# A change to a kernel

A Trainium2 kernel in Tile for eight cores. Each change is traced through the code before it is run; then its result is given, and at the end why.

## The inputs

From the reference program:

~~~python
kernel_name = 'mk_flamingo_gated_d1_seqx_r4_226f30'
~~~

The reference program's inputs, by name, type and shape, before any split over the cores:

~~~text
x: bfloat16 [4, 512, 256]
ctx_1024: bfloat16 [4, 512, 256]
fside_BxSx3_0: bfloat16 [4, 512, 3]
g_xattn: bfloat16 [1]
g_ffn: bfloat16 [1]
L0_xattn_Wq: bfloat16 [256, 256]
L0_xattn_bq: bfloat16 [256]
L0_xattn_Wk: bfloat16 [256, 256]
L0_xattn_bk: bfloat16 [256]
L0_xattn_Wv: bfloat16 [256, 256]
L0_xattn_bv: bfloat16 [256]
L0_xattn_Wo: bfloat16 [256, 256]
L0_xattn_bo: bfloat16 [256]
L0_xattn_dist_emb: bfloat16 [33, 16]
L0_ffn_gate_w: bfloat16 [16, 256]
L0_ffn_w1: bfloat16 [16, 256, 128]
L0_ffn_w3: bfloat16 [16, 256, 128]
L0_ffn_w2: bfloat16 [16, 128, 256]
~~~

## The kernel

This version passes the check below.

~~~python
import concourse.bass as bass
import concourse.tile as tile
from concourse import mybir
from concourse.masks import make_identity
BF = mybir.dt.bfloat16
F32 = mybir.dt.float32
ACT = mybir.ActivationFunctionType
OP = mybir.AluOpType
AXL = mybir.AxisListType
I32 = mybir.dt.int32
U16 = mybir.dt.uint16
ET = mybir.EngineType
AX = ("core_a", "core_b")
TBASE = 2178
BINS = [(5.0 * b / 32) ** 2 for b in range(33)]
def input_shard_spec():
    return {
        "x": (AX, "hbm", None),
        "ctx_1024": (AX, None, None),
        "fside_BxSx3_0": (AX, None, None),
    }
def kernel(tc, ins, outs):
    nc = tc.nc
    x_d, ctx_d, pos_d = ins["x"][0], ins["ctx_1024"][0], ins["fside_BxSx3_0"][0]
    emb_d = ins["L0_xattn_dist_emb"]
    out_d = outs[0]
    PE, V, S, G = nc.tensor, nc.vector, nc.scalar, nc.gpsimd
    with tc.sbuf_pool(name="c", bufs=1) as cp, \
         tc.sbuf_pool(name="w", bufs=2) as wk, \
         tc.psum_pool(name="big", bufs=2) as pb, \
         tc.psum_pool(name="sml", bufs=2) as ps, \
         tc.psum_pool(name="acc", bufs=2) as pa, \
         tc.manual_schedule():
        def T(shape, dt=BF, name=None):
            return cp.tile(shape, dt, name=name)
        def PS(dt=F32, name="p"):
            return ps.tile([128, 512], dt, tag="s", name=name)
        def PA(dt=F32, name="p"):
            return pa.tile([128, 512], dt, tag="a", name=name)
        xt = T([128, 2, 256], name="xt")
        cx = T([128, 4, 256], name="cx")
        wts = {n: T([128, 2, 256], name=n) for n in ("Wq", "Wk", "Wv", "Wo")}
        bcol = {n: T([128, 2], name=n) for n in ("bk", "bq", "bv")}
        bo = T([1, 256], name="bo")
        em = T([128, 33, 16], name="em")
        bkr = T([1, 256], name="bkr")
        posk = T([128, 4, 3], name="posk")
        gts = T([128, 2], name="gts")
        gw = T([16, 256], name="gw")
        w1 = T([128, 16, 2, 128], name="w1")
        w3 = T([128, 16, 2, 128], name="w3")
        w2 = T([128, 16, 256], name="w2")
        def ldw(eng, n):
            eng.dma_start(out=wts[n][:], in_=ins["L0_xattn_" + n].rearrange("(o p) n -> p o n", p=128))
        nc.scalar.dma_start(out=xt[:], in_=x_d.rearrange("(t p) d -> p t d", p=128))
        ldw(nc.scalar, "Wk")
        pid = nc.sync.partition_id()
        half = pid % 2
        cv = ctx_d.rearrange("(t p) d -> p t d", p=128)
        nc.sync.dma_start(out=cx[:, 0:2], in_=cv[:, bass.ds(half * 2, 2)])
        ldw(nc.sync, "Wq")
        nc.sync.dma_start(out=cx[:, 2:4], in_=cv[:, bass.ds(2 - half * 2, 2)])
        pv = pos_d.rearrange("(t p) c -> p t c", p=128)
        nc.sync.dma_start(out=posk[:, 0:2], in_=pv[:, bass.ds(half * 2, 2)])
        nc.sync.dma_start(out=posk[:, 2:4], in_=pv[:, bass.ds(2 - half * 2, 2)])
        ldw(nc.sync, "Wv")
        ldw(nc.sync, "Wo")
        nc.sync.dma_start(out=gts[:, 0:1], in_=ins["g_xattn"][:].partition_broadcast(128))
        nc.sync.dma_start(out=gts[:, 1:2], in_=ins["g_ffn"][:].partition_broadcast(128))
        nc.sync.dma_start(out=bkr[:], in_=ins["L0_xattn_bk"].rearrange("(o p) -> o p", o=1))
        nc.sync.dma_start(out=bo[:], in_=ins["L0_xattn_bo"].rearrange("(o p) -> o p", o=1))
        nc.sync.dma_start(out=gw[:], in_=ins["L0_ffn_gate_w"][:, :])
        for c in range(2):
            e = slice(c * 8, c * 8 + 8)
            nc.sync.dma_start(out=w1[:, e], in_=ins["L0_ffn_w1"][e].rearrange("e (p o) i -> p e o i", o=2))
            nc.sync.dma_start(out=w3[:, e], in_=ins["L0_ffn_w3"][e].rearrange("e (p o) i -> p e o i", o=2))
            nc.sync.dma_start(out=w2[:, e], in_=ins["L0_ffn_w2"][e].rearrange("e i h -> i e h"))
        wz = T([128, 256], name="wz")
        V.memset(wz[:], 0.0)
        ones = T([1, 128], name="ones")
        V.memset(ones[:], 1.0)
        mhalf = T([128, 2], F32, name="mhalf")
        V.memset(mhalf[:], -0.5)
        idf = T([128, 128], F32, name="idf")
        make_identity(nc, idf[:])
        idb = T([128, 128], name="idb")
        V.tensor_copy(idb[:], idf[:])
        VA = T([128, 4, 16, 17], name="VA")
        G.memset(VA[:, :, :, 16:17], 1.0)
        hmask = T([128, 4], F32, name="hmask")
        V.tensor_reduce(hmask[:], idf[:].rearrange("p (c h d) -> p h c d", c=2, d=16), AXL.XY, OP.add)
        M4 = T([128, 4, 128], name="M4")
        for n in ("bk", "bq", "bv"):
            nc.gpsimd.dma_start(out=bcol[n][:], in_=ins["L0_xattn_" + n].rearrange("(o p) -> p o", p=128))
        nc.gpsimd.dma_start(out=em[:], in_=emb_d[:, :].partition_broadcast(128))
        G.tensor_copy(M4[:], hmask[:].unsqueeze(2).to_broadcast([128, 4, 128]))
        atw = T([1, 1], F32, name="atw")
        S.activation(atw[:], ones[0:1, 0:1], ACT.Exp)
        warm = pb.tile([128, 2, 512], F32, tag="b", name="warm")
        def heat(n, dst=None):
            for _ in range(n):
                PE.matmul(warm[:, 0, 0:256] if dst is None else dst, wz[:, 0:128], wz[:], start=True, stop=True)
        heat(16)
        st = T([128, 2, 6], F32, name="st")
        mv1 = T([128, 2, 2], F32, name="mv1")
        rs1 = T([128, 2], F32, name="rs1")
        def ln1(t):
            V.bn_stats(st[:, t, :], xt[:, t, :])
            V.bn_aggr(mv1[:, t, :], st[:, t, :])
            V.tensor_scalar(rs1[:, t:t + 1], mv1[:, t, 1:2], 1e-5, None, OP.add)
            G.tensor_tensor(rs1[:, t:t + 1], rs1[:, t:t + 1], mhalf[:, 0:1], OP.pow)
        ln1(0)
        ln1(1)
        pk9 = T([128, 4, 9], name="pk9")
        pq9 = T([128, 2, 9], name="pq9")
        G.memset(pk9[:, :, 6:9], 1.0)
        G.memset(pq9[:, :, 3:6], 1.0)
        thr = T([128, 34], F32, name="thr")
        G.iota(thr[:], [[1, 34]], base=0, channel_multiplier=0, allow_small_or_imprecise_dtypes=True)
        G.tensor_tensor(thr[:], thr[:], thr[:], OP.mult)
        G.tensor_scalar(thr[:], thr[:], 25.0 / 1024, None, OP.mult)
        G.memset(thr[:, 33:34], 3e38)
        sx = T([128, 2, 2, 16], F32, name="sx")
        G.memset(sx[:], -60.0)
        VAg = T([128, 2, 16, 17], name="VAg")
        G.memset(VAg[:], 1.0)
        gl = T([128, 6], F32, name="gl")
        G.memset(gl[:], 0.0)
        oneb = T([128, 1], name="oneb")
        G.memset(oneb[:], 1.0)
        onec = T([128, 1], F32, name="onec")
        G.memset(onec[:], 1.0)
        psq = T([128, 4, 3], F32, name="psq")
        n2 = T([128, 4], F32, name="n2")
        def pos_rows():
            G.tensor_tensor(psq[:], posk[:, :, 0:3], posk[:, :, 0:3], OP.mult)
            G.tensor_tensor(n2[:], psq[:, :, 0], psq[:, :, 1], OP.add)
            G.tensor_tensor(n2[:], n2[:], psq[:, :, 2], OP.add)
            G.tensor_scalar(n2[:], n2[:], 1.0 - 2.0 ** -18, None, OP.mult)
            G.tensor_copy(pk9[:, :, 0:3], posk[:, :, 0:3])
            G.tensor_scalar(pq9[:, :, 0:3], posk[:, 0:2, 0:3], -2.0, None, OP.mult)
            for i in range(3):
                G.tensor_copy(pk9[:, :, 3 + i], n2[:])
                if i < 2:
                    G.tensor_tensor(n2[:], n2[:], pk9[:, :, 3 + i], OP.subtract)
            G.tensor_copy(pq9[:, :, 6:9], pk9[:, 0:2, 3:6])
        pos_rows()
        xh = T([128, 2, 256], name="xh")
        cT = T([128, 2, 512], name="cT")
        KT = T([128, 2, 512], name="KT")
        xT = T([128, 2, 256], name="xT")
        qs = T([128, 2, 256], name="qs")
        Qe = T([128, 2, 4, 256], name="Qe")
        bqf = T([128, 2], F32, name="bqf")
        tpc, kps, tpxs, qps, vps = {}, {}, {}, {}, {}
        def ctx_T_pe(hb):
            tp = tpc[hb] = PS(BF, "tpc") if hb == 0 else PA(BF, "tpc")
            for o in range(2):
                for k in range(2):
                    PE.transpose(tp[:, o * 256 + k * 128:o * 256 + (k + 1) * 128],
                                 cx[:, hb * 2 + k, o * 128:(o + 1) * 128], idb[:])
        def ctx_T_ev(hb):
            (V.tensor_copy if hb == 0 else S.copy)(cT[:, :, hb * 256:(hb + 1) * 256], tpc[hb][:].rearrange("p (o k) -> p o k", o=2))
        def k_pe(hb):
            kp = kps[hb] = PA(F32, "kp") if hb == 0 else PS(F32, "kp")
            for f in range(2):
                for o in range(2):
                    PE.matmul(kp[:, f * 256:(f + 1) * 256], wts["Wk"][:, o, f * 128:(f + 1) * 128],
                              cT[:, o, hb * 256:(hb + 1) * 256],
                              start=(f == 0 and o == 0), stop=(o == 1), skip_group_check=True)
        def k_ev(hb):
            ks = slice(hb * 256, (hb + 1) * 256)
            for f in range(2):
                src = kps[hb][:, f * 256:(f + 1) * 256]
                if hb == 0:
                    S.activation(KT[:, f, ks], src, ACT.Identity, bias=bcol["bk"][:, f:f + 1])
                else:
                    V.tensor_scalar(KT[:, f, ks], src, bkf[:, f:f + 1], None, OP.add)
        def xh_dve(t):
            V.tensor_scalar(xh[:, t, :], xt[:, t, :], mv1[:, t, 0:1], rs1[:, t:t + 1], OP.subtract, OP.mult)
        def x_T_pe(t):
            tp = tpxs[t] = PS(BF, "tpx")
            for o in range(2):
                PE.transpose(tp[:, o * 128:(o + 1) * 128], xh[:, t, o * 128:(o + 1) * 128], idb[:])
        def x_T_ev(t):
            V.tensor_copy(xT[:, :, t * 128:(t + 1) * 128], tpxs[t][:, 0:256].rearrange("p (o q) -> p o q", o=2))
        def q_pe(t):
            qp = qps[t] = PS(F32, "qp")
            for f in range(2):
                for o in range(2):
                    PE.matmul(qp[:, f * 128:(f + 1) * 128], wts["Wq"][:, o, f * 128:(f + 1) * 128],
                              xT[:, o, t * 128:(t + 1) * 128],
                              start=(f == 0 and o == 0), stop=(o == 1), skip_group_check=True)
        def q_ev(t, f):
            q = slice(t * 128, (t + 1) * 128)
            V.tensor_scalar(qs[:, f, q], qps[t][:, f * 128:(f + 1) * 128], bqf[:, f:f + 1], 0.25, OP.add, OP.mult)
            (G if t else V).tensor_tensor(Qe[:, f, :, q], qs[:, f, q].unsqueeze(1).to_broadcast([128, 4, 128]), M4[:], OP.mult)
        def v_pe(kb):
            vp = vps[kb] = PS(F32, "vp")
            for o in range(2):
                PE.matmul(vp[:, 0:256], cT[:, o, kb * 128:(kb + 1) * 128], wts["Wv"][:, o, :], start=(o == 0), stop=(o == 1))
        def v_ev(kb):
            V.tensor_copy(VA[:, kb, :, 0:16], vps[kb][:, 0:256].rearrange("p (h d) -> p h d", d=16))
        xh_dve(0)
        ctx_T_pe(0)
        ctx_T_ev(0)
        x_T_pe(0)
        x_T_ev(0)
        bkf = T([128, 2], F32, name="bkf")
        V.tensor_copy(bqf[:], bcol["bq"][:])
        f0 = T([128, 16], F32, name="f0")
        f0b = T([128, 16], name="f0b")
        Fd = T([128, 16, 128], name="Fd")
        k_pe(0)
        k_ev(0)
        q_pe(0)
        q_ev(0, 0)
        xh_dve(1)
        heat(1)
        ctx_T_pe(1)
        G.tensor_sub(f0[:], em[:, 0, :], em[:, 32, :])
        S.activation(f0b[:], f0[:], ACT.Exp)
        G.affine_select(Fd[:], f0b[:].unsqueeze(2).to_broadcast([128, 16, 128]), [[0, 16], [1, 128]],
                        OP.is_equal, 1.0, base=0, channel_multiplier=-1)
        pT = T([9, 6, 128], name="pT")
        cand = [T([128, 2, 2, 128], name="cand%d" % i) for i in range(2)]
        cnt = T([128, 2, 2], F32, name="cnt")
        ncand = T([1, 2], F32, name="ncand")
        ncandi = T([1, 3], I32, name="ncandi")
        nps = {}
        def near_T():
            tp = ps.tile([128, 1024], BF, tag="s", name="tpn")
            for i in range(6):
                src = pk9[:, i, :] if i < 4 else pq9[:, i - 4, :]
                PE.transpose(tp[0:9, i * 128:(i + 1) * 128], src, idb[:])
            V.tensor_copy(pT[:].rearrange("p a q -> p (a q)"), tp[0:9, 0:768])
        def near_d2(i):
            np_ = nps[i] = PS(F32, "nd")
            for k in range(2):
                PE.matmul(np_[:, k * 256:(k + 1) * 256], pT[:, i * 2 + k, :], pT[:, 4:6, :].rearrange("p a q -> p (a q)"),
                          start=(k == 0), stop=True, skip_group_check=True)
        def near_c(i):
            for qb in range(2):
                V.tensor_scalar(cand[i][:, :, qb, :], nps[i][:].rearrange("p (k a q) -> p k a q", k=2, a=2)[:, :, qb, :],
                                25.0, None, OP.is_lt, OP.add, accum_out=cnt[:, i, qb:qb + 1])
        def near_n():
            tp = PS(F32, "nn")
            PE.matmul(tp[0:1, 0:4], onec[:], cnt[:].rearrange("p i a -> p (i a)"), start=True, stop=True)
            V.tensor_copy(ncand[:], tp[0:1, 0:2])
            V.scalar_tensor_tensor(ncand[:], ncand[:], -128.0, tp[0:1, 2:4], OP.add, OP.add)
            V.tensor_scalar(ncandi[:, 0:2], ncand[:], 0.0, None, OP.max)
            V.scalar_tensor_tensor(ncandi[:, 2:3], ncand[:, 0:1], 0.0, ncand[:, 1:2], OP.max, OP.add)
        ex2 = T([128, 2, 2, 16], F32, name="ex2")
        def near_fix(qb):
            q = slice(qb * 128, (qb + 1) * 128)
            V.tensor_tensor(cand[0][:, qb, qb, :], cand[0][:, qb, qb, :], idb[:], OP.subtract)
            gp = PS(F32, "gp")
            for kb in range(4):
                c = cand[kb // 2][:, kb % 2, qb, :]
                for o in range(2):
                    PE.matmul(gp[:, o * 128:(o + 1) * 128], cx[:, kb, o * 128:(o + 1) * 128], c,
                              start=(kb == 0 and o == 0), stop=False, skip_group_check=True)
                PE.matmul(gp[:, 256:259], c, posk[:, kb, :], start=False, stop=(kb == 3), skip_group_check=True)
                PE.matmul(gp[:, 259:260], c, oneb[:], start=False, stop=(kb == 3), skip_group_check=True)
            pg = wk.tile([128, 4], F32, name="pg", bufs=1)
            V.tensor_copy(pg[:], gp[:, 256:260])
            cg = wk.tile([128, 2, 128], BF, name="cg", bufs=1)
            V.tensor_copy(cg[:].rearrange("p o q -> p (o q)"), gp[:, 0:256])
            kv = PS(F32, "kv")
            PE.matmul(kv[:, 0:256], ones[:], bkr[:], start=True, stop=False, skip_group_check=True)
            for o in range(2):
                PE.matmul(kv[:, 0:256], cg[:, o, :], wts["Wk"][:, o, :], start=False, stop=(o == 1), skip_group_check=True)
            for o in range(2):
                PE.matmul(kv[:, 256:512], cg[:, o, :], wts["Wv"][:, o, :], start=False, stop=(o == 1), skip_group_check=True)
            qr = PS(BF, "qr")
            for f in range(2):
                PE.transpose(qr[:, f * 128:(f + 1) * 128], qs[:, f, q], idb[:])
            kr = wk.tile([128, 256], BF, name="kr", bufs=1)
            V.tensor_copy(kr[:], kv[:, 0:256])
            V.tensor_copy(VAg[:, qb, :, 0:16], kv[:, 256:512].rearrange("p (h d) -> p h d", d=16))
            pr = wk.tile([128, 16, 16], F32, name="pr", bufs=1)
            V.tensor_tensor(pr[:].rearrange("p h d -> p (h d)"), kr[:], qr[:, 0:256], OP.mult)
            V.tensor_reduce(sx[:, qb, 1, :], pr[:], AXL.X, OP.add)
            G.tensor_scalar(gl[:, 4 + qb:5 + qb], pg[:, 3:4], 1.5, -1000.0, OP.is_gt, OP.mult)
            far = wk.tile([128, 1], F32, name="far", bufs=1)
            G.tensor_scalar(far[:], pg[:, 3:4], 0.5, 1e30, OP.is_lt, OP.mult)
            df = wk.tile([128, 3], F32, name="df", bufs=1)
            G.tensor_tensor(df[:], pg[:, 0:3], posk[:, qb, 0:3], OP.subtract)
            dd = wk.tile([128, 1], F32, name="dd", bufs=1)
            dq = wk.tile([128, 3], F32, name="dq", bufs=1)
            G.tensor_tensor(dq[:], df[:], df[:], OP.mult)
            G.tensor_tensor(dd[:], dq[:, 0:1], dq[:, 1:2], OP.add)
            G.tensor_tensor(dd[:], dd[:], dq[:, 2:3], OP.add)
            G.tensor_tensor(dd[:], dd[:], far[:], OP.add)
            ge = wk.tile([128, 34], F32, name="ge", bufs=1)
            G.tensor_scalar(ge[:], thr[:], dd[:], None, OP.is_le)
            oh = wk.tile([128, 33], F32, name="oh", bufs=1)
            G.tensor_tensor(oh[:], ge[:, 0:33], ge[:, 1:34], OP.subtract)
            eo = wk.tile([128, 33, 16], F32, name="eo", bufs=1)
            G.tensor_tensor(eo[:], em[:], oh[:].unsqueeze(2).to_broadcast([128, 33, 16]), OP.mult)
            n = 33
            while n > 1:
                m = n // 2
                G.tensor_tensor(eo[:, 0:m], eo[:, 0:m], eo[:, n - m:n], OP.add)
                n -= m
            G.tensor_copy(sx[:, qb, 0, :], eo[:, 0, :])
            G.tensor_tensor(sx[:, qb, 0, :], sx[:, qb, 0, :], em[:, 32, :], OP.subtract)
            G.tensor_tensor(sx[:, qb, 0, :], sx[:, qb, 0, :], sx[:, qb, 1, :], OP.add)
        ld = lambda i: nc.values_load(ncandi[0:1, i:i + 1], engines=[ET.PE, ET.DVE, ET.Pool], min_val=0, max_val=1 << 18)
        regs = {}
        def near_ld():
            regs[2] = ld(2)
        def near_if():
            with tc.If(regs[2] > 0):
                for qb in range(2):
                    with tc.If(ld(qb) > 0):
                        near_fix(qb)
        cor = T([128, 2, 16, 17], F32, name="cor")
        lim = T([128, 2, 16], F32, name="lim")
        def near_ex(qb):
            S.activation(ex2[:, qb].rearrange("p a h -> p (a h)"), sx[:, qb].rearrange("p a h -> p (a h)"), ACT.Exp)
        def near_cor(qb):
            df = wk.tile([128, 16], F32, name="cdf")
            V.tensor_tensor(df[:], ex2[:, qb, 0, :], ex2[:, qb, 1, :], OP.subtract)
            V.tensor_tensor(cor[:, qb], VAg[:, qb], df[:].unsqueeze(2).to_broadcast([128, 16, 17]), OP.mult)
            V.tensor_scalar(lim[:, qb], ex2[:, qb, 1, :], 0.25, 1e-25, OP.mult, OP.max)
        ctx_T_ev(1)
        q_ev(0, 1)
        V.tensor_copy(bkf[:], bcol["bk"][:])
        k_pe(1)
        P = {(qb, kb): T([128, 16, 128], name="P%d%d" % (qb, kb)) for qb in range(2) for kb in range(4)}
        op = {}
        tg = T([128, 2], F32, name="tg")
        gwT = T([128, 2, 16], F32, name="gwT")
        KB = {0: (1, 0, 2, 3), 1: (1, 0, 2, 3)}
        def dec(n):
            return n // 8, KB[n // 8][n // 2 % 4], n % 2
        def scores(n):
            qb, kb, j = dec(n)
            q = slice(qb * 128, (qb + 1) * 128)
            k = slice(kb * 128, (kb + 1) * 128)
            sp = pb.tile([128, 8, 128], F32, tag="b", name="sp")
            for c in range(2):
                rows = slice(c * 64, c * 64 + 64)
                PE.matmul(sp[:, c * 4:c * 4 + 4, :], KT[rows, j, k], Qe[rows, j, :, q], start=True, stop=True)
            return sp
        def exps(n, sp):
            qb, kb, j = dec(n)
            S.activation(P[qb, kb][:, j * 8:j * 8 + 8, :], sp[:], ACT.Exp)
        def dmul(n):
            qb, kb, j = dec(n)
            if qb == kb:
                t = P[qb, kb][:, j * 8:j * 8 + 8, :]
                (V if j else G).tensor_tensor(t, t, Fd[:, j * 8:j * 8 + 8, :], OP.mult)
        def av(n):
            qb, kb, j = dec(n)
            first = qb not in op
            if first:
                op[qb] = PA(F32, "op%d" % qb)
            ov = op[qb][:, 0:272].rearrange("p (h d) -> p h d", d=17)
            for h in range(j * 8, j * 8 + 8):
                PE.matmul(ov[:, h, :], P[qb, kb][:, h, :], VA[:, kb, h, :],
                          start=(first and h == j * 8), stop=(n % 8 >= 6), skip_group_check=True)
        x1 = T([128, 2, 256], F32, name="x1")
        x2T = T([128, 2, 256], name="x2T")
        sT = T([16, 256], name="sT")
        mine = [T([128, 256 + 8 * t], name="mine%d" % t) for t in range(2)]
        every = [T([128, 8, 256 + 8 * t], name="every%d" % t) for t in range(2)]
        unsafe = T([128, 1], F32, name="unsafe")
        unsafei = T([1, 1], I32, name="unsafei")
        bb = T([1, 256], name="bb")
        rsum = T([128, 2], F32, name="rsum")
        def post(qb, main=True):
            q = slice(qb * 128, (qb + 1) * 128)
            ov = op[qb][:, 0:272].rearrange("p (h d) -> p h d", d=17)
            if main:
                oc = wk.tile([128, 16, 17], F32, name="oc")
                V.tensor_tensor(oc[:], ov, cor[:, qb], OP.add)
                ov = oc[:]
            rec = wk.tile([128, 16], F32, name="rec")
            V.reciprocal(rec[:], ov[:, :, 16])
            at = wk.tile([128, 16, 16], BF, name="at")
            V.tensor_tensor(at[:], ov[:, :, 0:16], rec[:].unsqueeze(2).to_broadcast([128, 16, 16]), OP.mult)
            yield "at"
            if main:
                ok = wk.tile([128, 16], F32, name="ok")
                V.scalar_tensor_tensor(ok[:], ov[:, :, 16], 1.0, lim[:, qb], OP.mult, OP.is_gt, accum_out=gl[:, qb:qb + 1])
                V.tensor_scalar(ok[:], ov[:, :, 16], 1e25, None, OP.is_lt, OP.add, accum_out=gl[:, 2 + qb:3 + qb])
            tp = PS(BF, "tpa")
            aT = wk.tile([128, 2, 128], BF, name="aT")
            for o in range(2):
                PE.transpose(tp[:, o * 128:(o + 1) * 128], at[:].rearrange("p h d -> p (h d)")[:, o * 128:(o + 1) * 128], idb[:])
            V.tensor_copy(aT[:].rearrange("p o q -> p (o q)"), tp[:, 0:256])
            yield "aT"
            pp = PS(F32, "pp")
            PE.matmul(pp[:, 0:256], ones[:], bb[:], start=True, stop=False)
            for o in range(2):
                PE.matmul(pp[:, 0:256], aT[:, o, :], wts["Wo"][:, o, :], start=False, stop=(o == 1))
            V.scalar_tensor_tensor(x1[:, qb, :], pp[:, 0:256], tg[:, 0:1], xt[:, qb, :], OP.mult, OP.add)
            st = wk.tile([128, 6], F32, name="l2st")
            mv = wk.tile([128, 2], F32, name="l2mv")
            rs = wk.tile([128, 1], F32, name="l2rs")
            V.bn_stats(st[:], x1[:, qb, :])
            V.bn_aggr(mv[:], st[:])
            V.tensor_scalar(rs[:], mv[:, 1:2], 1e-5, None, OP.add)
            G.tensor_tensor(rs[:], rs[:], mhalf[:, 0:1], OP.pow)
            yield "rs"
            xf = wk.tile([128, 256], F32, name="xf")
            V.tensor_scalar(xf[:], x1[:, qb, :], mv[:, 0:1], rs[:], OP.subtract, OP.mult)
            yield "xf"
            tp = PS(F32, "tpf")
            for o in range(2):
                PE.transpose(tp[:, o * 128:(o + 1) * 128], xf[:].rearrange("p (a o) -> p o a", o=2)[:, o, :], idf[:])
            tv = tp[:, 0:256].rearrange("p (o t) -> p o t", o=2)
            V.tensor_copy(x2T[:, :, q], tv)
            xfT = wk.tile([128, 2, 128], F32, name="xfT")
            if qb == 0:
                V.tensor_copy(xfT[:], tv)
            else:
                S.copy(xfT[:], tv)
            yield "x2T"
            lp = PS(F32, "lp")
            for o in range(2):
                PE.matmul(lp[:, 0:16], xfT[:, o, :], gwT[:, o, :], start=(o == 0), stop=(o == 1))
            yield "lp"
            m8 = wk.tile([128, 8], F32, name="m8")
            V.max(m8[:], lp[:, 0:16])
            lg = wk.tile([128, 16], F32, name="lg")
            V.tensor_copy(lg[:], lp[:, 0:16])
            nm = wk.tile([128, 1], F32, name="nm")
            V.tensor_scalar(nm[:], m8[:, 0:1], -0.5, None, OP.mult)
            ex = wk.tile([128, 16], F32, name="ex")
            th = wk.tile([128, 16], F32, name="th")
            S.activation(th[:], lg[:], ACT.Tanh, bias=nm[:], scale=0.5)
            V.memset(m8[:, 4:8], 3e38)
            mr = wk.tile([128, 16], F32, name="mr")
            V.match_replace(mr[:], m8[:], lg[:], -3e38)
            V.tensor_tensor(mr[:], mr[:], lg[:], OP.is_lt)
            yield "ex"
            sc = wk.tile([128, 16], BF, name="sc")
            sm = wk.tile([128, 1], F32, name="sm")
            den = wk.tile([128, 16], F32, name="den")
            V.tensor_scalar(den[:], th[:], -1.0, 1.0, OP.mult, OP.add)
            V.scalar_tensor_tensor(ex[:], th[:], 1.0, mr[:], OP.add, OP.mult)
            V.reciprocal(den[:], den[:])
            V.scalar_tensor_tensor(sc[:], ex[:], 1.0, den[:], OP.mult, OP.mult, accum_out=sm[:])
            yield "sc"
            tp = PS(BF, "tps")
            PE.transpose(tp[0:16, 0:128], sc[:], idb[:])
            V.tensor_copy(sT[:, q], tp[0:16, 0:128])
            V.reciprocal(sm[:], sm[:])
            V.tensor_tensor(rsum[:, qb:qb + 1], sm[:], tg[:, 1:2], OP.mult)
            yield "sT"
        def flag():
            V.memset(mine[1][:, 257:264], 0.0)
            V.tensor_reduce(unsafe[:], gl[:], AXL.X, OP.add)
            V.tensor_scalar(mine[1][:, 256:257], unsafe[:], 63.5, None, OP.is_lt)
        yp = {}
        gt, mm, aa = {}, {}, {}
        def gu(qb, blk, parts):
            q = slice(qb * 128, (qb + 1) * 128)
            if 0 in parts:
                gt[qb, blk] = pb.tile([128, 2, 512], F32, tag="b", name="gu")
            t = gt[qb, blk]
            for part in parts:
                b, w = ((0, w1), (1, w3))[part // 2]
                for j in (part % 2 * 2, part % 2 * 2 + 1):
                    for o in range(2):
                        PE.matmul(t[:, b, j * 128:(j + 1) * 128], w[:, blk * 4 + j, o, :], x2T[:, o, q],
                                  start=(j == 0 and o == 0), stop=(o == 1), skip_group_check=True)
            if 3 in parts:
                m = mm[qb, blk] = wk.tile([128, 512], BF, name="m", bufs=4)
                S.activation(m[:], t[:, 0, :], ACT.Silu)
        def mu(qb, blk):
            m2 = wk.tile([128, 512], BF, name="m2", bufs=6)
            V.tensor_tensor(m2[:], mm[qb, blk][:], gt[qb, blk][:, 1, :], OP.mult)
            mm[qb, blk] = m2
        sbp = {}
        def sb(qb, blk):
            q = slice(qb * 128, (qb + 1) * 128)
            t = sbp[qb, blk] = PS(F32, "sb")
            for j in range(4):
                e = blk * 4 + j
                PE.matmul(t[:, j * 128:(j + 1) * 128], idb[0:16, e:e + 1].to_broadcast([16, 128]), sT[:, q],
                          start=(j == 0), stop=True, skip_group_check=True)
        def ms(qb, blk, how):
            a = aa[qb, blk] = wk.tile([128, 512], BF, name="a", bufs=4)
            if how == "dve":
                V.tensor_tensor(a[:], mm[qb, blk][:], sbp[qb, blk][:], OP.mult)
                return
            sc = wk.tile([128, 512], BF, name="sbs")
            S.copy(sc[:], sbp[qb, blk][:])
            (G if how == "pool" else V).tensor_tensor(a[:], mm[qb, blk][:], sc[:], OP.mult)
        def dn(qb, blk):
            if blk == 0:
                yp[qb] = PA(F32, "yp%d" % qb)
            for j in range(4):
                e = blk * 4 + j
                PE.matmul(yp[qb][:, 0:256], aa[qb, blk][:, j * 128:(j + 1) * 128], w2[:, e, :], start=(e == 0), stop=(e == 15))
        def fin(qb):
            V.scalar_tensor_tensor(mine[qb][:, 0:256], yp[qb][:, 0:256], rsum[:, qb:qb + 1], x1[:, qb, :], OP.mult, OP.add)
        sps = {0: scores(0)}
        gps = {}
        def gate_pe():
            tp = gps[0] = PS(BF, "tpg")
            for o in range(2):
                PE.transpose(tp[:, o * 16:(o + 1) * 16], gw[:].rearrange("e (a o) -> e o a", o=2)[:, o, :], idb[0:16, 0:16])
            V.tensor_copy(gwT[:].rearrange("p o e -> p (o e)"), tp[:, 0:32])
        def bias_pe():
            tp = PS(F32, "tpb")
            PE.matmul(tp[0:1, 0:256], ones[:, 0:1], bo[:], start=True, stop=False)
            for o in range(2):
                PE.matmul(tp[0:1, 0:256], bcol["bv"][:, o:o + 1], wts["Wo"][:, o, :], start=False, stop=(o == 1))
            V.tensor_copy(bb[:], tp[0:1, 0:256])
        def go(g, upto):
            for tag in g:
                if tag == upto:
                    return
        def hot(qb, k):
            for _ in range(k):
                PE.matmul(op[qb][:, 272:512], wz[:, 0:128], wz[:, 0:240], start=False, stop=True, skip_group_check=True)
        def hot0(k):
            for _ in range(k):
                PE.matmul(op[0][:, 272:512], wz[:, 0:128], wz[:, 0:240], start=False, stop=True, skip_group_check=True)
        p0, p1 = post(0), post(1)
        diag = {m for m in range(16) if dec(m)[0] == dec(m)[1]}
        L = lambda f, *a: (lambda: f(*a))
        steps = {
            0: [L(k_ev, 1), L(v_pe, 1), L(v_ev, 1)],
            1: [L(v_pe, 0), L(v_ev, 0), L(x_T_pe, 1), L(x_T_ev, 1)],
            2: [L(dmul, 2), L(av, 0), L(near_T), L(q_pe, 1), L(q_ev, 1, 0), L(q_ev, 1, 1)],
            3: [L(av, 1), L(dmul, 3), L(near_d2, 0), L(v_pe, 2), L(v_ev, 2)],
            4: [L(near_d2, 1), L(near_c, 0), L(hot0, 1)],
            5: [L(v_pe, 3), L(near_c, 1), L(v_ev, 3), L(av, 3), L(av, 4)],
            6: [L(near_n), L(av, 2), L(av, 5), L(hot, 0, 1)],
            7: [L(av, 6), lambda: S.activation(tg[:], gts[:], ACT.Tanh), L(hot, 0, 1), L(near_ld)],
            8: [L(dmul, 8), L(near_if), L(av, 7), L(hot, 0, 1)],
            9: [L(bias_pe), L(near_ex, 0), L(near_ex, 1), L(near_cor, 0), L(dmul, 9), L(gate_pe), L(hot, 0, 1)],
            10: [L(go, p0, "at"), L(av, 9), L(hot, 1, 2)],
            11: [L(near_cor, 1), L(av, 8), L(av, 10), L(go, p0, "aT"), L(hot, 1, 1)],
            12: [L(go, p0, "rs"), L(av, 11), L(hot, 1, 2)],
            13: [L(av, 12), L(go, p0, "xf"), L(hot, 1, 2)],
            14: [L(go, p0, "x2T"), L(av, 13), L(hot, 1, 1)],
            15: [L(go, p0, "lp"), L(av, 14), L(hot, 1, 1)],
        }
        for n in range(16):
            if n + 1 < 16:
                sps[n + 1] = scores(n + 1)
            exps(n, sps[n])
            for f in steps[n]:
                f()
        av(15)
        go(p1, "at")
        gu(0, 0, (0, 1))
        go(p1, "aT")
        gu(0, 0, (2, 3))
        go(p0, "ex")
        go(p1, "rs")
        gu(0, 1, (0, 1, 2, 3))
        mu(0, 0)
        go(p1, "xf")
        go(p0, "sc")
        gu(0, 2, (0, 1))
        go(p1, "x2T")
        flag()
        mu(0, 1)
        go(p0, "sT")
        gu(0, 2, (2, 3))
        go(p1, "lp")
        sb(0, 0)
        ms(0, 0, "pool")
        go(p1, "ex")
        gu(0, 3, (0, 1, 2, 3))
        mu(0, 2)
        sb(0, 1)
        ms(0, 1, "pool")
        go(p1, "sc")
        gu(1, 0, (0, 1, 2, 3))
        go(p1, "sT")
        mu(0, 3)
        dn(0, 0)
        sb(0, 2)
        ms(0, 2, "pool")
        gu(1, 1, (0, 1, 2, 3))
        mu(1, 0)
        dn(0, 1)
        sb(0, 3)
        ms(0, 3, "pool")
        sb(1, 0)
        ms(1, 0, "dve")
        gu(1, 2, (0, 1, 2, 3))
        mu(1, 1)
        dn(0, 2)
        sb(1, 1)
        ms(1, 1, "dve")
        gu(1, 3, (0, 1, 2, 3))
        mu(1, 2)
        dn(0, 3)
        fin(0)
        dn(1, 0)
        sb(1, 2)
        ms(1, 2, "dve")
        mu(1, 3)
        dn(1, 1)
        sb(1, 3)
        ms(1, 3, "dve")
        dn(1, 2)
        dn(1, 3)
        fin(1)
        def dense():
            posk2 = T([16, 96], name="posk2")
            posq2 = T([32, 24], name="posq2")
            half2 = nc.sync.partition_id() % 2
            kv = pos_d.rearrange("(a b) c -> a (b c)", a=16)
            nc.sync.dma_start(out=posk2[0:8], in_=kv[bass.ds(half2 * 8, 8), :])
            nc.sync.dma_start(out=posk2[8:16], in_=kv[bass.ds(8 - half2 * 8, 8), :])
            nc.sync.dma_start(out=posq2[:], in_=pos_d.rearrange("(a b) c -> a (b c)", a=64)[bass.ds(half2 * 32, 32), :])
            emb = T([33, 16], name="emb")
            nc.sync.dma_start(out=emb[:], in_=emb_d[:, :])
            pq_ps = PS(F32, "pq_ps")
            pqx = T([32, 3, 8, 16], name="pqx")
            V.tensor_copy(pqx[:], posq2[:].rearrange("a (g c) -> a c g", c=3).unsqueeze(3).to_broadcast([32, 3, 8, 16]))
            pkx = T([16, 6, 8, 16], name="pkx")
            for i in range(2):
                V.tensor_copy(pkx[:, i * 3:i * 3 + 3],
                              posk2[:].rearrange("a (p s c) -> a s c p", s=2, c=3)[:, i].unsqueeze(2).to_broadcast([16, 3, 8, 16]))
            embx = T([33, 8, 16], name="embx")
            V.tensor_copy(embx[:], emb[:].unsqueeze(1).to_broadcast([33, 8, 16]))
            for c in range(3):
                PE.matmul(pq_ps[:, c * 32:(c + 1) * 32], pqx[:, c].rearrange("a g p -> a (g p)"), idb[0:32, 0:32],
                          start=(c == 0), stop=True, skip_group_check=True)
            for c in range(3):
                for i in range(2):
                    o = 96 + (c * 2 + i) * 16
                    PE.matmul(pq_ps[:, o:o + 16], pkx[:, i * 3 + c].rearrange("a g p -> a (g p)"), idb[0:16, 0:16],
                              start=False, stop=True, skip_group_check=True)
            pqk = T([128, 192], F32, name="pqk")
            V.tensor_copy(pqk[:], pq_ps[:, 0:192])
            embr = PS(F32, "embr")
            PE.matmul(embr[:, 0:33], embx[:].rearrange("a g p -> a (g p)"), idb[0:33, 0:33], start=True, stop=True)
            table = T([128, 6536], name="table")
            V.memset(table[:], 0.0)
            tv = table[:, TBASE:TBASE + 2178].rearrange("p (a b s) -> p a b s", a=33, s=2)
            eb = T([128, 33], F32, name="eb")
            V.tensor_copy(eb[:], embr[:, 0:33])
            V.tensor_copy(tv[:, :, :, 0], eb[:].unsqueeze(2).to_broadcast([128, 33, 33]))
            V.tensor_copy(tv[:, :, :, 1], eb[:].unsqueeze(1).to_broadcast([128, 33, 33]))
            ones16 = T([16, 128], name="ones16")
            V.memset(ones16[:], 1.0)
            idperm = idb[:].rearrange("p (g h) -> p h g", h=16)
            mx = T([128, 16, 128], F32, name="mx")
            nmd = T([16, 16, 128], name="nmd")
            def bias(qg):
                acc = wk.tile([128, 8, 32], F32, name="dacc", bufs=1)
                d = wk.tile([128, 8, 32], F32, name="dd2", bufs=1)
                y = wk.tile([128, 8, 2, 16], F32, name="dy", bufs=1)
                V.memset(acc[:], 0.0)
                V.memset(y[:], 0.0)
                for c in range(3):
                    V.tensor_tensor(d[:], pqk[:, c * 32 + qg * 8:c * 32 + qg * 8 + 8].unsqueeze(2).to_broadcast([128, 8, 32]),
                                    pqk[:, 96 + c * 32:96 + c * 32 + 32].unsqueeze(1).to_broadcast([128, 8, 32]), OP.subtract)
                    V.tensor_tensor(d[:], d[:], d[:], OP.mult)
                    V.tensor_tensor(acc[:], acc[:], d[:], OP.add)
                yf = y[:].rearrange("p a b c -> p a (b c)")
                for b in range(1, 33):
                    V.scalar_tensor_tensor(yf, acc[:], BINS[b], yf, OP.is_ge, OP.add)
                t0 = wk.tile([128, 8, 16], F32, name="dt0", bufs=1)
                V.tensor_scalar(t0[:], y[:, :, 0, :], 66.0, float(TBASE), OP.mult, OP.add)
                idx = wk.tile([128, 4, 8, 4], U16, name="didx")
                for kb in range(4):
                    V.scalar_tensor_tensor(idx[:, kb], y[:, :, 1, kb * 4:kb * 4 + 4], 2.0, t0[:, :, kb * 4:kb * 4 + 4], OP.mult, OP.add)
                for kb in range(4):
                    g = wk.tile([128, 1024], BF, name="gat%d_%d" % (qg % 2, kb), bufs=1)
                    G.indirect_copy(g[:].rearrange("p (i e) -> p i e", e=2), table[:].rearrange("p (i e) -> p i e", e=2),
                                    idx[:, kb].rearrange("p a b -> p (a b)"), i_know_this_is_slow=True)
                    gat[qg, kb] = g
            hm8 = T([128, 8], F32, name="hm8")
            V.tensor_reduce(hm8[:], idf[:].rearrange("p (h d) -> p h d", d=16), AXL.X, OP.add)
            Q8 = T([128, 2, 8, 256], name="Q8")
            for f in range(2):
                for h in range(8):
                    V.tensor_scalar(Q8[:, f, h, :], qs[:, f, :], hm8[:, h:h + 1], None, OP.mult)
            gat = {}
            for qb in range(2):
                for qg in range(qb * 2, qb * 2 + 2):
                    bias(qg)
                op[qb] = PA(F32, "opd")
                ov = op[qb][:, 0:272].rearrange("p (h d) -> p h d", d=17)
                for rnd in range(2):
                    for kb in range(4):
                        Pt = P[qb, kb]
                        for w in range(2):
                            sp = pb.tile([128, 2, 512], F32, tag="b", name="spd")
                            for b in range(2):
                                q0 = qb * 128 + (w * 2 + b) * 32
                                qg, r0 = q0 // 64, (q0 % 64) // 8
                                for r in range(4):
                                    PE.matmul(sp[:, b, :].rearrange("p (h q) -> p h q", q=32)[:, :, r * 8:(r + 1) * 8],
                                              gat[qg, kb][:, (r0 + r) * 128:(r0 + r + 1) * 128], idperm,
                                              start=(r == 0), stop=False, skip_group_check=True)
                                if rnd:
                                    PE.matmul(sp[:, b, :], ones16[:], nmd[:, :, (w * 2 + b) * 32:(w * 2 + b) * 32 + 32],
                                              start=False, stop=False, skip_group_check=True)
                                for f in range(2):
                                    PE.matmul(sp[:, b, f * 256:f * 256 + 256].rearrange("p (h q) -> p h q", q=32),
                                              KT[:, f, kb * 128:(kb + 1) * 128], Q8[:, f, :, q0:q0 + 32],
                                              start=False, stop=True, skip_group_check=True)
                            spv = sp[:].rearrange("p b (h q) -> p b h q", q=32)
                            cols = slice(w * 64, w * 64 + 64)
                            if rnd:
                                S.activation(Pt[:, :, cols].rearrange("p h (b q) -> p b h q", b=2), spv, ACT.Exp)
                            else:
                                mv = mx[:, :, cols].rearrange("p h (b q) -> p b h q", b=2)
                                if kb == 0:
                                    V.tensor_copy(mv, spv)
                                else:
                                    V.tensor_tensor(mv, mv, spv, OP.max)
                        if rnd:
                            for h in range(16):
                                PE.matmul(ov[:, h, :], Pt[:, h, :], VA[:, kb, h, :], start=(kb == 0 and h == 0), stop=(kb == 3),
                                          skip_group_check=True)
                    if not rnd:
                        nm = wk.tile([128, 16], F32, name="dnm", bufs=1)
                        for g4 in range(4):
                            tp = PS(F32, "tmx")
                            for h in range(4):
                                PE.transpose(tp[:, h * 128:(h + 1) * 128], mx[:, g4 * 4 + h, :], idf[:])
                            V.tensor_reduce(nm[:, g4 * 4:g4 * 4 + 4], tp[:].rearrange("p (h k) -> p h k", h=4), AXL.X, OP.max)
                        nmb = wk.tile([128, 16], BF, name="dnmb", bufs=1)
                        V.tensor_scalar(nmb[:], nm[:], -1.0, None, OP.mult)
                        tp = PS(BF, "tnm")
                        PE.transpose(tp[0:16, 0:128], nmb[:], idb[:])
                        V.tensor_tensor(nmd[:], tp[0:16, 0:128].unsqueeze(1).to_broadcast([16, 16, 128]),
                                        idb[0:16, 0:16].unsqueeze(2).to_broadcast([16, 16, 128]), OP.mult)
                for _ in post(qb, main=False):
                    pass
                for blk in range(4):
                    gu(qb, blk, (0, 1, 2, 3))
                    mu(qb, blk)
                    sb(qb, blk)
                    ms(qb, blk, "dve")
                    dn(qb, blk)
                fin(qb)
        def send(every):
            with tc.collective(replica_groups=[list(range(8))], shared_outs=[e[:] for e in every], sems=2) as cc:
                for t in range(2):
                    cc.remote_dma_broadcast_einops(every[t][:], mine[t][:], remote_sem=cc.sems[t], repeat="R p f -> S p R f")
                    cc.wait_inc(cc.sems[t], 16, acquire=[every[t][:]])
            for t in range(2):
                nc.sync.dma_start(out=out_d.rearrange("b (h t p) d -> t p (b h) d", h=2, p=128)[t], in_=every[t][:, :, 0:256])
        send(every)
        V.tensor_reduce(unsafe[:], every[1][:, :, 256], AXL.X, OP.add)
        tp = PS(F32, "gd")
        PE.matmul(tp[0:1, 0:1], onec[:], unsafe[:], start=True, stop=True)
        V.tensor_copy(unsafei[:], tp[0:1, 0:1])
        rvu = nc.values_load(unsafei[0:1, 0:1], min_val=0, max_val=1 << 16)
        with tc.If(rvu > 0):
            dense()
            send(every)
~~~

## The check

Each version is built for the chip and then run in the instruction-level simulator with its race detector on. The run must end, and the outputs must be finite and agree with the reference within bounds. A version can fail by a data race, a semaphore race, a deadlock, NaN or inf, wrong values, a read of memory that it has not written, or a refusal by the build. The simulator fills memory that was never written with NaN and refuses most reads of bytes that still belong to an earlier tile. Tile gives a tile its slot at its first write; tiles of one tag take their slots in the order in which the code first writes them, while other ready work may be reordered; a deadlock over slots is found when the kernel is built.

## Change 1, to the kernel above

~~~diff
--- before.py
+++ after.py
@@ -216,12 +216,8 @@
         q_pe(0)
         q_ev(0, 0)
         xh_dve(1)
-        heat(1)
         ctx_T_pe(1)
-        G.tensor_sub(f0[:], em[:, 0, :], em[:, 32, :])
-        S.activation(f0b[:], f0[:], ACT.Exp)
-        G.affine_select(Fd[:], f0b[:].unsqueeze(2).to_broadcast([128, 16, 128]), [[0, 16], [1, 128]],
-                        OP.is_equal, 1.0, base=0, channel_multiplier=-1)
+        heat(5)
         pT = T([9, 6, 128], name="pT")
         cand = [T([128, 2, 2, 128], name="cand%d" % i) for i in range(2)]
         cnt = T([128, 2, 2], F32, name="cnt")
@@ -325,11 +321,15 @@
             V.tensor_tensor(cor[:, qb], VAg[:, qb], df[:].unsqueeze(2).to_broadcast([128, 16, 17]), OP.mult)
             V.tensor_scalar(lim[:, qb], ex2[:, qb, 1, :], 0.25, 1e-25, OP.mult, OP.max)
         ctx_T_ev(1)
+        V.tensor_sub(f0[:], em[:, 0, :], em[:, 32, :])
+        S.activation(f0b[:], f0[:], ACT.Exp)
+        G.affine_select(Fd[:], f0b[:].unsqueeze(2).to_broadcast([128, 16, 128]), [[0, 16], [1, 128]],
+                        OP.is_equal, 1.0, base=0, channel_multiplier=-1)
         q_ev(0, 1)
         V.tensor_copy(bkf[:], bcol["bk"][:])
-        k_pe(1)
         P = {(qb, kb): T([128, 16, 128], name="P%d%d" % (qb, kb)) for qb in range(2) for kb in range(4)}
         op = {}
+        started = set()
         tg = T([128, 2], F32, name="tg")
         gwT = T([128, 2, 16], F32, name="gwT")
         KB = {0: (1, 0, 2, 3), 1: (1, 0, 2, 3)}
@@ -354,8 +354,9 @@
                 (V if j else G).tensor_tensor(t, t, Fd[:, j * 8:j * 8 + 8, :], OP.mult)
         def av(n):
             qb, kb, j = dec(n)
-            first = qb not in op
-            if first:
+            first = qb not in started
+            started.add(qb)
+            if qb not in op:
                 op[qb] = PA(F32, "op%d" % qb)
             ov = op[qb][:, 0:272].rearrange("p (h d) -> p h d", d=17)
             for h in range(j * 8, j * 8 + 8):
@@ -500,6 +501,7 @@
         def fin(qb):
             V.scalar_tensor_tensor(mine[qb][:, 0:256], yp[qb][:, 0:256], rsum[:, qb:qb + 1], x1[:, qb, :], OP.mult, OP.add)
         sps = {0: scores(0)}
+        k_pe(1)
         gps = {}
         def gate_pe():
             tp = gps[0] = PS(BF, "tpg")
@@ -520,28 +522,31 @@
             for _ in range(k):
                 PE.matmul(op[qb][:, 272:512], wz[:, 0:128], wz[:, 0:240], start=False, stop=True, skip_group_check=True)
         def hot0(k):
-            for _ in range(k):
-                PE.matmul(op[0][:, 272:512], wz[:, 0:128], wz[:, 0:240], start=False, stop=True, skip_group_check=True)
+            new = 0 not in op
+            if new:
+                op[0] = PA(F32, "op0")
+            for i in range(k):
+                PE.matmul(op[0][:, 272:512], wz[:, 0:128], wz[:, 0:240], start=(new and i == 0), stop=True, skip_group_check=True)
         p0, p1 = post(0), post(1)
         diag = {m for m in range(16) if dec(m)[0] == dec(m)[1]}
         L = lambda f, *a: (lambda: f(*a))
         steps = {
             0: [L(k_ev, 1), L(v_pe, 1), L(v_ev, 1)],
-            1: [L(v_pe, 0), L(v_ev, 0), L(x_T_pe, 1), L(x_T_ev, 1)],
+            1: [L(v_pe, 0), L(v_ev, 0), L(x_T_pe, 1), L(x_T_ev, 1), L(hot0, 1)],
             2: [L(dmul, 2), L(av, 0), L(near_T), L(q_pe, 1), L(q_ev, 1, 0), L(q_ev, 1, 1)],
             3: [L(av, 1), L(dmul, 3), L(near_d2, 0), L(v_pe, 2), L(v_ev, 2)],
-            4: [L(near_d2, 1), L(near_c, 0), L(hot0, 1)],
+            4: [L(near_d2, 1), L(near_c, 0), L(hot0, 2)],
             5: [L(v_pe, 3), L(near_c, 1), L(v_ev, 3), L(av, 3), L(av, 4)],
-            6: [L(near_n), L(av, 2), L(av, 5), L(hot, 0, 1)],
-            7: [L(av, 6), lambda: S.activation(tg[:], gts[:], ACT.Tanh), L(hot, 0, 1), L(near_ld)],
-            8: [L(dmul, 8), L(near_if), L(av, 7), L(hot, 0, 1)],
+            6: [L(near_n), L(av, 2), L(av, 5), L(hot, 0, 2)],
+            7: [L(av, 6), lambda: S.activation(tg[:], gts[:], ACT.Tanh), L(hot, 0, 2), L(near_ld)],
+            8: [L(dmul, 8), L(near_if), L(av, 7), L(hot, 0, 2)],
             9: [L(bias_pe), L(near_ex, 0), L(near_ex, 1), L(near_cor, 0), L(dmul, 9), L(gate_pe), L(hot, 0, 1)],
             10: [L(go, p0, "at"), L(av, 9), L(hot, 1, 2)],
             11: [L(near_cor, 1), L(av, 8), L(av, 10), L(go, p0, "aT"), L(hot, 1, 1)],
             12: [L(go, p0, "rs"), L(av, 11), L(hot, 1, 2)],
             13: [L(av, 12), L(go, p0, "xf"), L(hot, 1, 2)],
-            14: [L(go, p0, "x2T"), L(av, 13), L(hot, 1, 1)],
-            15: [L(go, p0, "lp"), L(av, 14), L(hot, 1, 1)],
+            14: [L(go, p0, "x2T"), L(av, 13), L(hot, 1, 2)],
+            15: [L(go, p0, "lp"), L(av, 14), L(hot, 1, 2)],
         }
         for n in range(16):
             if n + 1 < 16:
~~~

### Trace

1. Hunks in order.
 - Hunk 1: `heat(1)` before `ctx_T_pe(1)` becomes `heat(5)` after it (tile `warm`, pool `big`, tag "b"). The three lines for `f0`, `f0b`, `Fd` leave this place.
 - Hunk 2: those lines return after `ctx_T_ev(1)`, with the subtraction on V instead of G. `k_pe(1)` leaves, and `started = set()` arrives.
 - Hunk 3: `av` takes `first` from `started`, and creates `op[qb]` only if missing.
 - Hunk 4: `k_pe(1)` now follows `sps = {0: scores(0)}` (pool `sml`, tag "s").
 - Hunk 5: `hot0` may create `op[0]` (pool `acc`, tag "a") with a start flag. A `hot0` is added to step 1, and filler counts change in steps 4, 6, 7, 8, 14 and 15.

2. Does `heat(5)` disturb tag "b", which has two slots of two banks? `warm` is first written by `heat(16)` and takes one slot. `heat(5)` writes it again, still before `scores(0)`, which takes the other. `scores(1)` needs `warm`'s slot, and the last access to `warm` is now the fifth matmul, earlier on the same PE queue. Nothing reads `warm`, and each matmul has `start=True, stop=True` on the zeroed `wz`. So tag "b" can proceed.

3. Is the moved subtraction legal and fed? `V.tensor_sub(f0[:], em[:, 0, :], em[:, 32, :])` has two bf16 SBUF inputs of [128,16], both starting at partition 0, and an fp32 SBUF output. Different start quadrants, the hazard the Trainium skill's VectorE page describes, do not arise. `em` is written whole by the gpsimd DMA issued well before, a dependency that Tile tracks.
 `f0` goes to `S.activation(f0b...)`, then to G's `affine_select`, in that code order. The first reader of `Fd` is `dmul(2)` (n=2: qb 0, kb 0, j 0), on G after the select. `dmul(3)` on V waits for it across engines. Written before read holds for all three names.

4. Could the new queue order form a cycle? S now runs `k_ev(0)`, the copy in `ctx_T_ev(1)`, the `f0b` Exp, then `exps(0)`. The Exp waits for V's subtraction. V before it has `q_ev(0,0)` and `xh_dve(1)`, and neither needs the S Exp. The V subtraction needs only the DMA of `em`. G's `affine_select` needs the Exp. Before it G has the constant and position work, which needs no score. Every edge points to an earlier line of code, so no cycle.

5. Does `scores(0)` need anything of `k_pe(1)`? `dec(0)` gives qb 0, kb `KB[0][0]` = 1, j 0. It reads `KT[rows, 0, 128:256]`, which `k_ev(0)` wrote over keys 0:256, and `Qe[rows, 0, :, 0:128]` from `q_ev(0, 0)`. Block 1 of the keys lies in hb 0.
 `scores(1)` reads f=1 of the same areas: `KT` from `k_ev(0)` and `Qe` from `q_ev(0, 1)`, which precedes it. `scores(2)` and `scores(3)` use kb 0. The first need of hb 1 is `scores(4)` with kb 2, issued in trip n=3, while `k_ev(1)` is in step 0. So the later projection arrives in time.

6. Does moving `k_pe(1)` reorder tag "s"? Its tiles in code order are `tpc`(0), `tpx`(0), `qp`(0), `kp`(1), `vp`(1). `ctx_T_pe(1)` uses `PA`, and `scores(0)` uses tag "b", so no "s" tile slips in between. `kp` takes the slot of `tpx`(0), read by `x_T_ev(0)` earlier. `vp`(1) takes that of `qp`(0), whose last reader `q_ev(0, 1)` is an earlier V line.
 Inputs are `wts["Wk"]` and `cT[:, o, 256:512]` from `ctx_T_ev(1)`, also earlier. `k_ev(1)` reads `bkf`, copied before `scores(0)`. This order is unchanged in substance.

7. Now tag "a", also two slots. The sequence was `kp`(0), `tpc`(1), `op0`, `op1`, `yp0`, `yp1`. With `hot0` in step 1, `op0` is first written one step sooner and is still third. It takes the slot of `kp`(0), whose readers are the two `S.activation` calls of `k_ev(0)`, earlier in code and waiting on nothing later. `op1` still comes at `av(9)`, after `ctx_T_ev(1)` frees the other slot. Step 1 comes before every other use of `op[0]`, so the `hot` calls find the entry.

8. What do the written-bits do? In step 1 `new` is True and i=0 gives `start=True` on columns 272:512 of `op0`. The bank's bits clear, zeros land there, and those bits are set.
 In step 2 `av(0)` has `first` True because `started` is empty, and `started.add(0)` follows. `op[0]` exists and is kept. At h=0 `start=True` clears the whole bank again over all four quadrants (the Trainium skill's PSUM page gives this zero region as the full 2 KiB bank), including 272:512. That loses only zeros nobody reads. h=1 to 7 find clear bits and overwrite.
 `av(1)` has `first` False, so h=8 to 15 find clear bits in columns 136:272 and overwrite. Later `av(3)`, `av(4)`, `av(2)` and the rest accumulate.
 Would leaving `first = qb not in op` have mattered? Then no clear would occur at `av(0)`, but the `started` set avoids that question.

9. Later `hot0(2)` in step 4: `new` is False, so `start=False`. The bits on 272:512 were cleared by `av(0)`: the first matmul overwrites with zero and the second adds zero. Columns 0:272 are untouched. The matmul output is 240 fp32 inside one 512-column bank, and `post` reads only `op[qb][:, 0:272]`.

10. For qb 1: `av(9)` in step 10 runs first, `started` lacks 1, `op[1]` is created, and h=8 starts. `hot(1, 2)` follows it. The added fillers in steps 14 and 15 come after `av(13)` and `av(14)`, and before `go(p1, "at")` reads the bank after `av(15)`. Those in steps 6 to 8 precede the read of `op[0]` in step 10's `go(p0, "at")`. Tile orders PE writes against that V read by bank, so no collision.

11. `dense()` assigns `op[qb] = PA(F32, "opd")` itself and uses explicit start flags, so `started` does not reach it. `near_if` and the collective sends are untouched, and no semaphore is written by hand in the changed lines. SBUF sizes do not grow.

12. Weighing: slots keep their order in every tag, reads follow writes, and no cycle forms. The riskiest new access is the early start on `op[0]` in step 1 followed by the accumulation of `av(0)`. It is closed by `first = qb not in started`, which gives `av(0)` its own clearing matmul. The forecast is a pass.

Verdict before the run: it passes the check (chance of passing: 95 in 100).

### Result

The version passed the check.

## Why change 1 passed

A near version read memory that it had not written, or went out of bounds:

~~~text
concourse.bass_interp.WorkerFailure: Worker process crashed during simulation: 1 (exit code 1), 2 (exit code 1), 3 (exit code 1), 4 (exit code 1), 5 (exit code 1), 6 (exit code 1), 7 (exit code 1), 8 (exit code 1)
Worker 1 raised RuntimeError: Attempt to read data for psum tensor op0_354 (id: 14) accessed memory that's potentially conflicting with
- kp_260 (line 39, id: 4)
(The other workers' errors are in this exception's `raised`, and on stderr.)
~~~

From that version to this one:

~~~diff
--- before.py
+++ after.py
@@ -330,5 +330,5 @@
         P = {(qb, kb): T([128, 16, 128], name="P%d%d" % (qb, kb)) for qb in range(2) for kb in range(4)}
         op = {}
-        started, heated = set(), set()
+        started = set()
         tg = T([128, 2], F32, name="tg")
         gwT = T([128, 2, 16], F32, name="gwT")
@@ -523,9 +523,9 @@
                 PE.matmul(op[qb][:, 272:512], wz[:, 0:128], wz[:, 0:240], start=False, stop=True, skip_group_check=True)
         def hot0(k):
-            if 0 not in op:
+            new = 0 not in op
+            if new:
                 op[0] = PA(F32, "op0")
-                heated.add(0)
-            for _ in range(k):
-                PE.matmul(op[0][:, 272:512], wz[:, 0:128], wz[:, 0:240], start=False, stop=True, skip_group_check=True)
+            for i in range(k):
+                PE.matmul(op[0][:, 272:512], wz[:, 0:128], wz[:, 0:240], start=(new and i == 0), stop=True, skip_group_check=True)
         p0, p1 = post(0), post(1)
         diag = {m for m in range(16) if dec(m)[0] == dec(m)[1]}
~~~

The place most likely to break is the first write of `op0`. Tag "a" has two slots: `kp` and `tpc` take them, so `op0` takes over `kp`'s slot. The change lets `hot0` make that first write in step 1, ahead of `av(0)`; in the kernel before the change, `av(0)` came first with `start=True`.

The near version's `hot0` issued that matmul with `start=False`. Its run stopped with an attempt to read data for `op0_354` conflicting with `kp_260`. The rule is on the PSUM skill page: without `first_mm`, a matmul adds where the written bit is set. The bits that `kp`'s matmuls had set survived, so in columns 272:512 the zeros would be added to `kp`'s data. The message does not name the instruction, but the two versions differ in effect only in the start flag of `hot0`'s first matmul, so the read is that matmul's.

Here `start=(new and i == 0)` clears the bank's bits on that one matmul and overwrites. `av(0)` then starts again with `start=True`, and the later `hot0(2)` runs with `new` False. Nothing reads columns 272:512, so the near version's harm on a chip is doubtful (not run).

The trace in hindsight. Step 8 decided it: it ran `hot0` with `new` True and reached `start=True`; step 7 had found the slot of `kp`(0). Step 12 is false in "It is closed by `first = qb not in started`, which gives `av(0)` its own clearing matmul": the near version already kept `started` and failed. The closing line is `start=(new and i == 0)`, which acts before `av(0)`. After that start, the bits of columns 0:272 are already clear, so `av(0)` would overwrite there without its own clear. Step 8 is also wrong in "That loses only zeros nobody reads": the start of `av(0)` clears written-bits, not data, so the zeros stay. The pass settles, for the simulator, the moved `k_pe(1)` and the slot order. No step rested on left-out lines.

To carry over. When a filler matmul becomes the first write of a reused PSUM slot, check that this matmul itself carries the start flag; a start on a later matmul comes too late for it.
